# A change to a kernel

A Trainium2 kernel in raw Bass. Each change is traced through the code before it is run; then its result is given, and at the end why.

## The inputs

From the reference program:

~~~python
kernel_name = 'mk_recurrent_d1_jaxref_r4_c4e8fe'
_drawn_inputs = setup_inputs
def setup_inputs(seed: int=0):
    np.random.seed(seed)
    _w = jnp.asarray
    def _L0_attn_setup():
        import jax, jax.numpy as jnp
        import numpy as np
        B, N, E = (4, 1024, 512)
        H_DIM = 512
        HEADS = 16
        DH = H_DIM // HEADS
        LN_EPS = 1e-05
        def _heads(t):
            b, n, _ = t.shape
            return t.reshape(b, n, HEADS, DH).transpose(0, 2, 1, 3)
        def _layernorm(x, g, b):
            mu = jnp.mean(x, axis=-1, keepdims=True)
            var = jnp.mean(jnp.square(x - mu), axis=-1, keepdims=True)
            return (x - mu) * jax.lax.rsqrt(var + LN_EPS) * g + b
        key = jax.random.key(seed)
        ks = jax.random.split(key, 10)
        s = 1.0 / np.sqrt(E)
        so = 1.0 / np.sqrt(H_DIM)
        return {'x': jax.random.normal(ks[0], (B, N, E), jnp.float32), 'Wqk': jax.random.normal(ks[1], (E, H_DIM), jnp.float32) * s, 'bqk': jnp.zeros((H_DIM,), jnp.float32), 'Wv': jax.random.normal(ks[2], (E, H_DIM), jnp.float32) * s, 'bv': jnp.zeros((H_DIM,), jnp.float32), 'Wu': jax.random.normal(ks[3], (E, H_DIM), jnp.float32) * s, 'bu': jnp.zeros((H_DIM,), jnp.float32), 'Wo': jax.random.normal(ks[4], (H_DIM, E), jnp.float32) * so, 'bo': jnp.zeros((E,), jnp.float32), 'ln_g': jnp.ones((H_DIM,), jnp.float32), 'ln_b': jnp.zeros((H_DIM,), jnp.float32)}
    _L0_attn_in = _L0_attn_setup()
    def _L0_ffn_setup():
        import jax, jax.numpy as jnp
        import numpy as np
        DIM_IN = 512
        DIM_HIDDEN = 2048
        key = jax.random.key(seed)
        k_x, k_g, k_u, k_d = jax.random.split(key, 4)
        s_in = 1.0 / np.sqrt(DIM_IN)
        s_hid = 1.0 / np.sqrt(DIM_HIDDEN)
        x = jax.random.normal(k_x, (4, 512, DIM_IN), dtype=jnp.float32)
        w_gate = jax.random.uniform(k_g, (DIM_HIDDEN, DIM_IN), jnp.float32, -s_in, s_in)
        w_up = jax.random.uniform(k_u, (DIM_HIDDEN, DIM_IN), jnp.float32, -s_in, s_in)
        w_down = jax.random.uniform(k_d, (DIM_IN, DIM_HIDDEN), jnp.float32, -s_hid, s_hid)
        return {'x': x, 'w_gate': w_gate, 'w_up': w_up, 'w_down': w_down}
    _L0_ffn_in = _L0_ffn_setup()
    _d = {'L0_attn_x': _L0_attn_in['x'], 'L0_attn_Wqk': _L0_attn_in['Wqk'], 'L0_attn_bqk': _L0_attn_in['bqk'], 'L0_attn_Wv': _L0_attn_in['Wv'], 'L0_attn_bv': _L0_attn_in['bv'], 'L0_attn_Wu': _L0_attn_in['Wu'], 'L0_attn_bu': _L0_attn_in['bu'], 'L0_attn_Wo': _L0_attn_in['Wo'], 'L0_attn_bo': _L0_attn_in['bo'], 'L0_attn_ln_g': _L0_attn_in['ln_g'], 'L0_attn_ln_b': _L0_attn_in['ln_b'], 'L0_ffn_w_gate': _L0_ffn_in['w_gate'], 'L0_ffn_w_up': _L0_ffn_in['w_up'], 'L0_ffn_w_down': _L0_ffn_in['w_down']}
    _x0 = _d['L0_attn_x']
    _d['L0_attn_x'] = jax.random.normal(jax.random.fold_in(jax.random.key(seed), 1), (1, 2048, 512), dtype=_x0.dtype)
    del _x0
    return _d
def setup_inputs(seed=0):
    import zlib
    import numpy as np
    out = dict(_drawn_inputs(seed))
    spreads = {'L0_attn_bqk': (0.0, 0.458),
     'L0_attn_bv': (0.0, 0.569),
     'L0_attn_bu': (0.0, 0.8),
     'L0_attn_bo': (0.0, 0.8),
     'L0_attn_ln_g': (1.0, 0.6),
     'L0_attn_ln_b': (0.0, 0.8)}
    factors = {}
    for name, (base, spread) in spreads.items():
        noise = np.random.default_rng([zlib.crc32(name.encode()), seed]).standard_normal(out[name].shape)
        drawn = base * np.exp(spread * noise) if base else spread * noise
        out[name] = jnp.asarray(drawn.astype(out[name].dtype))
    for name, factor in factors.items():
        out[name] = (out[name] * factor).astype(out[name].dtype)
    return out
~~~

## The kernel

This version passes the check below. Parts that the changes do not touch are left out, as marked.

~~~python
from contextlib import ExitStack
import numpy as np
import concourse.bass as bass
from concourse import mybir
from concourse.alu_op_type import AluOpType as ALU
ACT = mybir.ActivationFunctionType
F32 = mybir.dt.float32
F32R = mybir.dt.float32r
P = 128
TILE = 512
EPS = 1e-5
WARM_UP, WARM_UP_X = 20, 9
# ... lines 13 to 17 left out
def build(nc, x, xT, w_in, w_down, w_v, w_o, bqk, bu, bo, ln_g, ln_b, bv, outT):
    N, D = x.shape
    NT = N // TILE
    NB = TILE // P
    NK = D // P
    NCP = w_down.shape[0]
    NG = w_in.shape[0]
    OP = 2 * P
    SLOT = N_PROD * OP
    assert D == TILE and NT == 4 and NB == 4 and NK == 4 and NG == 2 * NCP + 4
    K0, U0, GATE0 = 0, 2, 4
    LAST = 2 * NG - 1
    ctx = ExitStack()
    with ctx:
        def sb(name, shape, dt=F32):
            return ctx.enter_context(nc.sbuf_tensor(name, shape, dt))
        def sem(name):
            return ctx.enter_context(nc.semaphore(name))
        def scratch(name, shape):
            return nc.dram_tensor(name, shape, F32).ap()
        q_dram = scratch("q_dram", (NT, P, NK, TILE))
        u_dram = scratch("u_dram", (NT, P, NK, TILE))
        y_dram = scratch("y_dram", (NT, P, NK, TILE))
        g_dram = scratch("g_dram", (2, P, NK, TILE))
        xb_hi = [sb(f"xb{j}_hi", [P, NK, TILE], F32R) for j in range(2)]
        xb_lo = [sb(f"xb{j}_lo", [P, NK, TILE], F32R) for j in range(2)]
        xt_hi = sb("xt_hi", [P, 8, TILE], F32R)
        xt_lo = sb("xt_lo", [P, 8, TILE], F32R)
        wop_hi = sb("wop_hi", [P, 2 * SLOT], F32R)
        wop_lo = sb("wop_lo", [P, 2 * SLOT], F32R)
        wd_hi = sb("wd_hi", [P, 2, TILE], F32R)
        wd_lo = sb("wd_lo", [P, 2, TILE], F32R)
        h_hi = sb("h_hi", [P, 4, TILE], F32R)
        h_lo = sb("h_lo", [P, 4, TILE], F32R)
        raw = sb("raw", [P, 4, TILE])
        raw_down = sb("raw_down", [P, 2, TILE])
        wsum = sb("wsum", [P, 4, OP])
        p1 = sb("p1", [P, TILE])
        u2 = sb("u2", [P, TILE])
        u3 = sb("u3", [P, TILE])
        g = sb("g", [P, 4, TILE])
        hb = sb("hb", [P, 4, TILE])
        f = sb("f", [P, 8, TILE])
        ra = sb("ra", [P, 8, TILE])
        rb = sb("rb", [P, 8, TILE])
        kvblk = sb("kvblk", [P, NK, P])
# ... lines 64 to 71 stand in the diff
        half = sb("half", [P, NB])
        bv_all = u3
        BQK, BU, BO, LNG, LNB = range(5)
        bank = [ctx.enter_context(nc.psum_tensor(f"bank{b}", [P, TILE], F32)) for b in range(8)]
        BA, BB, BC, BD = range(4)
        consts_loaded = sem("consts_loaded")
        bv_loaded = sem("bv_loaded")
        x_loaded = [[sem(f"x{j}_loaded{b}") for b in range(NB)] for j in range(2)]
        w_loaded = [sem(f"w_loaded{j}") for j in range(2)]
# ... lines 81 to 85 left out
        xt_loaded = [sem(f"xt_loaded{t}") for t in range(NT)]
        wo_loaded = sem("wo_loaded")
        q_stored = [sem(f"q_stored{j}") for j in range(2)]
        u_stored = [sem(f"u_stored{j}") for j in range(2)]
        g_stored = sem("g_stored")
        y_stored = sem("y_stored")
# ... lines 92 to 102 stand in the diff
        z_normal = sem("z_normal")
        tr_ready = sem("tr_ready")
        x_copied = sem("x_copied")
# ... lines 106 to 116 left out
        w_split = sem("w_split")
# ... lines 118 to 121 left out
        u2_done = sem("u2_done")
        u3_done = sem("u3_done")
        c11_done = sem("c11_done")
        c22_done = sem("c22_done")
        c21_done = sem("c21_done")
        c12_done = sem("c12_done")
# ... lines 128 to 142 left out
        o_ready = sem("o_ready")
# ... lines 144 to 157 left out
        def nat(i):
            return half_of(f if i < 2 else rb, i % 2)
# ... lines 160 to 169 left out
        def v_ring(p):
            return (NG + 1) * p
        def parts(r, n):
            return 4 * r + n + (r > 0) + (r > NG + 1)
# ... lines 174 to 179 left out
        def wv_of(tensor, p, k, columns=slice(0, TILE)):
            at = k * TILE if p == 0 else 2 * SLOT - (k + 1) * TILE
            return tensor[:, at + columns.start:at + columns.stop]
        V_PIECES = [[(0, slice(0, TILE)), (1, slice(0, TILE)), (2, slice(0, TILE)), (3, own), (3, spill)]
                    for own, spill in ((slice(0, OP), slice(OP, TILE)), (slice(OP, TILE), slice(0, OP)))]
        def raw_slot(r):
            return raw[:, 2 * (r % 2):2 * (r % 2) + 2, :]
        def raw_of(gamma):
            return raw_slot(ring(gamma))
        def raw_v(p, k):
            return raw_slot(v_ring(p) + k // 2)[:, k % 2, :]
# ... lines 191 to 205 left out
        def gate(p, c):
            return NG * p + GATE0 + 2 * c
        def up(p, c):
            return gate(p, c) + 1
# ... lines 210 to 214 left out
            return (4 if t == 2 else 0) + m
        def prods(gamma, n=N_PROD):
# ... lines 217 to 232 stand in the diff
                r = ring(gamma)
                sp.wait_ge(w_split, parts(r, 0) if gamma % NG == 0 else parts(r - 2, 4))
                sp.dma_start(raw_of(gamma), w_in[gamma % NG]).then_inc(w_loaded[r % 2], 16)
# ... lines 236 to 244 left out
            def store_u(p, g_):
                sp.wait_ge(u_done, 6 * p + 3 * (g_ + 1))
                sp.wait_ge(c11_done, group(p, U0 + g_) + 1)
                for j in range(2):
                    sp.dma_start(u_dram[2 * p + j][:, 2 * g_:2 * g_ + 2, :], (hb, g)[g_][:, j::2, :])\
# ... lines 250 to 257 stand in the diff
                             (cols[:, BO, :], bo), (cols[:, LNG, :], ln_g), (cols[:, LNB, :], ln_b)):
                sp.dma_start(dst, src).then_inc(consts_loaded, 16)
# ... lines 260 to 262 left out
            for p in range(2):
# ... lines 264 to 269 left out
                load_raw(gate(p, 0))
# ... lines 271 to 274 left out
                for c in range(NCP):
                    if c < NCP - 1:
# ... lines 277 to 283 stand in the diff
                        load_raw(group(1, K0 + 1))
                    load_down(NCP * p + c + 1)
                    if p == 0 and c == 1:
# ... lines 287 to 289 left out
                        load_x(2)
                        load_x(3)
                    if p == 1 and c == 0:
                        sp.wait_ge(kv_added, 1 + NT)
# ... lines 294 to 298 left out
                    if p == 1 and c % 2 == 0 and 2 <= c <= 6:
                        s = c // 2
                        sp.wait_ge(o_ready, NB * s)
# ... lines 302 to 306 left out
            sp.wait_ge(w_split, parts(ring(LAST), 4))
            sp.dma_start(raw[:, :, :], w_o).then_inc(wo_loaded, 16)
            sp.wait_ge(o_ready, NB * NT)
            sp.dma_start(y_fp32(0), y_dram[0]).then_inc(y_loaded[0], 16)
            sp.wait_ge(h_done, 3 * 2 * NCP)
            sp.wait_ge(c11_done, LAST + 1)
# ... lines 313 to 320 left out
            def store_out(t, m, done, n):
                sp.wait_ge(done, n)
# ... lines 323 to 325 left out
            sp.wait_ge(zt_ready, NK * NT)
            sp.dma_start(gate_of(1), g_dram[1]).then_inc(g_loaded[1], 16)
            sp.wait_ge(y_done, NK * NT)
# ... lines 329 to 333 left out
            for t in range(1, NT - 1):
                for m in range(NK):
                    store_out(t, m, out_done_pool, NK * t + m + 1)
            for m in range(NK):
                store_out(NT - 1, m, out_done_dve, m + 1)
# ... lines 339 to 347 stand in the diff
                if gamma >= 1:
                    pool.wait_ge(w_split, parts(ring(gamma - 1), 4))
                pool.tensor_tensor(wsum[:, 0, :], c1[:, 0:OP], c1[:, OP:2 * OP], ALU.add).then_inc(s_sum, 1)
                pool.tensor_tensor(wsum[:, 2, :], c0[:, 0:OP], c1[:, 0:OP], ALU.subtract).then_inc(s_sum, 1)
                pool.wait_ge(s_sum, 4 * gamma + 1)
                pool.tensor_tensor(wsum[:, 1, :], wsum[:, 0, :], c0[:, 0:OP], ALU.subtract).then_inc(s_sum, 1)
                pool.wait_ge(s_sum, 4 * gamma + 3)
                pool.tensor_tensor(wsum[:, 3, :], c0[:, OP:2 * OP], wsum[:, 1, :], ALU.subtract).then_inc(s_sum, 1)
            def weight_los(gamma, which=range(4)):
# ... lines 357 to 359 left out
                for n in which:
                    src, op, ops = operands[n]
                    pool.wait_ge(w_hi, parts(ring(gamma), n + 1))
                    pool.tensor_tensor(wop(wop_lo, gamma, op, ops), src, f32(wop(wop_hi, gamma, op, ops)), ALU.subtract)\
                        .then_inc(w_split, 1)
            def weights(gamma):
# ... lines 366 to 373 stand in the diff
            def down_los(C):
                for u in range(2):
                    pool.wait_ge(d_hi, 2 * C + u + 1)
                    pool.tensor_tensor(wd_lo[:, u, :], raw_down[:, u, :], f32(wd_hi[:, u, :]), ALU.subtract)\
                        .then_inc(d_split, 1)
            def token_sums(p):
                b21, b12, b22 = (two(ra, o) for o in (1, 2, 3))
                pool.wait_ge(x_copied, 2 * NB * (p + 1))
                pool.tensor_tensor(two(rb, T3), b22, b12, ALU.subtract).then_inc(t_sum_pool, 1)
                pool.wait_ge(t_sum_dve, 2 * p + 2)
                pool.tensor_tensor(two(rb, T4), b21, two(rb, T2), ALU.subtract).then_inc(t_sum_pool, 1)
            pool.memset(half[:, :], -0.5).then_inc(half_ready, 1)
            pool.memset(ident[:, :], 0.0).then_inc(ident_zeroed, 1)
            pool.wait_ge(ident_zeroed, 1)
# ... lines 388 to 395 stand in the diff
            for p in range(2):
                if p == 0:
# ... lines 398 to 405 left out
                weights(gate(p, 1))
                for c in range(1, NCP):
                    weights(up(p, c))
                    if c < NCP - 1:
                        weights(gate(p, c + 1))
                    elif p == 0:
                        token_sums(1)
                        wv_los(1)
                    down_los(NCP * p + c)
                    if p == 0 and c in (3, 5):
                        power(2 + c // 4)
                    if p == 1 and c % 2 == 1:
                        power(NT + c // 2)
            for k in range(NK):
                pool.wait_ge(wo_hi, k + 1)
                pool.tensor_tensor(wo_of(wop_lo, k), raw[:, k, :], f32(wo_of(wop_hi, k)), ALU.subtract)\
                    .then_inc(wo_split, 1)
            for t in range(NT - 1):
                pool.wait_ge(xt_loaded[t], 16)
                for m in range(NK):
                    pool.wait_ge(s_taken, NK * t + m + 1)
                    pool.tensor_tensor(residual(t)[:, m, :], gate_of(t)[:, m, :], residual(t)[:, m, :], ALU.add)\
                        .then_inc(out_done_pool, 1)
        @block.scalar
        def _(act):
            def weight_his(gamma, which=range(4)):
                if gamma > LAST:
# ... lines 433 to 441 left out
                if 0 in which:
                    act.wait_ge(w_loaded[r % 2], 16 * raw_loads(r))
# ... lines 444 to 449 left out
                if 1 in which:
# ... lines 451 to 453 left out
                if 2 in which:
# ... lines 455 to 459 left out
                if 3 in which:
# ... lines 461 to 463 left out
            def wv_his(p, which=range(5)):
                r = v_ring(p)
                for n in which:
                    k, part = V_PIECES[p][n]
                    if n in (0, 2):
                        act.wait_ge(w_loaded[(r + k // 2) % 2], 16 * (1 if p == 0 else raw_loads(r - 2 + k // 2) + 1))
                    if p == 1 and n == 0:
                        act.wait_ge(prod_done, prods(gate(0, NCP - 1)))
                    if p == 1 and n == len(V_PIECES[p]) - 1:
                        act.wait_ge(prod_done, prods(up(0, NCP - 1), 6))
                    act.activation(wv_of(wop_hi, p, k, part), raw_v(p, k)[:, part], ACT.Copy).then_inc(w_hi, 1)
# ... lines 475 to 480 left out
            def x_normals(i):
                act.wait_ge(ln_shift, i)
                for b in range(NB):
                    act.activation(nat(i)[:, b, :], nat(i)[:, b, :], ACT.Identity, bias=shift[:, b:b + 1],
                                   scale=rstd[:, b:b + 1]).then_inc(x_normal, 1)
            def x_copy(i, b):
                tokens = slice(b * P, (b + 1) * P)
                act.wait_ge(tr_ready, NB * i + b + 1)
# ... lines 489 to 496 stand in the diff
                    act.activation(xb_hi[i][:, :, tokens], half_of(ra, i)[:, :, tokens], ACT.Copy).then_inc(x_hi, 1)
            def x_op_his(which):
                for n in which:
# ... lines 500 to 502 left out
                    else:
                        act.wait_ge(x_copied, NB * NT)
# ... lines 505 to 512 left out
                        act.wait_ge(t_sum_pool, 2 * p + (1 if op == T3 else 2))
                    act.activation(two(xt_hi, op), two(rb, op), ACT.Copy).then_inc(t_hi, 1)
            def v_silus(i, blocks):
# ... lines 516 to 528 stand in the diff
                act.wait_ge(prod_done, prods(gamma, 1))
                if gamma >= 1:
                    act.wait_ge(u2_done, gamma)
                act.activation(p1[:, :], bank[BA][:, :], ACT.Copy).then_inc(p1_done, 1)
            def k_elus(p, j, meanwhile):
# ... lines 534 to 538 left out
                act.activation(kq[0][:, 2 * j, :], bank[BA][:, :], ACT.Identity, bias=cols[:, BQK, 2 * j:2 * j + 1])\
                   .then_inc(c11_done, 1)
# ... lines 541 to 544 left out
                for n, (i, done) in enumerate(((BLOCK_22, c22_done), (BLOCK_11, c11_done), (BLOCK_21, c21_done),
                                               (BLOCK_12, c12_done))):
                    if n == 3:
                        meanwhile()
                    act.wait_ge(done, gamma + 1)
# ... lines 550 to 552 left out
            def u_silus(p, j):
                gamma = group(p, U0 + j)
                home = (hb, g)[j]
                def in_place(i, done):
                    act.wait_ge(done, gamma + 1)
# ... lines 558 to 563 left out
                act.activation(home[:, BLOCK_11, :], bank[BA][:, :], ACT.Silu, bias=cols[:, BU, 2 * j:2 * j + 1])\
                   .then_inc(c11_done, 1)
                in_place(BLOCK_21, c21_done)
                in_place(BLOCK_12, c12_done)
# ... lines 568 to 576 left out
            def gate_silus(gamma):
                def in_place(i, done):
                    act.wait_ge(done, gamma + 1)
# ... lines 580 to 584 left out
                act.activation(g[:, BLOCK_11, :], bank[BA][:, :], ACT.Silu).then_inc(c11_done, 1)
                in_place(BLOCK_21, c21_done)
                in_place(BLOCK_12, c12_done)
            def h_his(C, gamma):
                if C >= 1:
                    act.wait_ge(f_ready, 8 * C)
                def rounded(i, done, n):
                    act.wait_ge(done, n)
# ... lines 593 to 608 left out
            def wo_his(ks):
                act.wait_ge(wo_loaded, 16)
                for k in ks:
                    act.wait_ge(prod_done, prods(gate(1, NCP - 1)) if k < NK - 1 else prods(LAST, 6))
                    act.activation(wo_of(wop_hi, k), raw[:, k, :], ACT.Copy).then_inc(wo_hi, 1)
            def y_his(t):
                if t < NT - 1:
                    act.wait_ge(y_loaded[t], 16)
                else:
                    act.wait_ge(y_done, NK * NT)
                act.wait_ge(prod_done, prods(LAST, (3, 5, 7, 6)[t]))
                for m in range(NK):
                    act.activation(y_part(xb_hi, xt_hi, t)[:, m, :], y_fp32(t)[:, m, :], ACT.Copy).then_inc(y_hi, 1)
            for p in range(2):
                if p == 1:
                    t_his(1)
                    for b in range(NB):
                        v_silus(2, range(b, b + 1))
                    v_silus(3, range(0, NB))
# ... lines 628 to 630 left out
                    snapshot(group(1, K0))
                else:
                    weight_his(group(0, K0), range(3, 4))
                    snapshot(group(0, K0))
                    v_silus(1, range(3, NB))
                    weight_his(group(0, K0 + 1))
                k_elus(p, 0, lambda: snapshot(group(p, K0 + 1)))
                weight_his(group(p, U0))
                k_elus(p, 1, lambda: snapshot(group(p, U0)))
# ... lines 640 to 642 left out
                snapshot(group(p, U0 + 1))
                weight_his(gate(p, 0))
                u_silus(p, 1)
                k_nats(2 * p + 1)
                snapshot(gate(p, 0))
                weight_his(up(p, 0))
                down_his(NCP * p)
                gate_silus(gate(p, 0))
                weight_his(gate(p, 1))
                snapshot(up(p, 0))
# ... lines 653 to 661 stand in the diff
                        wo_his(range(0, NK - 1))
                    else:
# ... lines 664 to 670 left out
                    snapshot(up(p, c))
# ... lines 672 to 674 left out
                    if p == 0 and c == NCP - 1:
                        x_op_his(range(1, 2))
                        wv_his(1, range(0, 4))
                        x_op_his(range(2, 3))
# ... lines 679 to 686 stand in the diff
            y_his(2)
# ... lines 688 to 722 stand in the diff
                    tokens = slice(b * P, (b + 1) * P)
                    dve.tensor_tensor(xb_lo[i][:, :, tokens], half_of(ra, i)[:, :, tokens], f32(xb_hi[i][:, :, tokens]),
                                      ALU.subtract).then_inc(x_split, 1)
            def x_op_los(n):
                j, o = ((1, 0), (0, 0), (0, 1), (1, 1))[n]
                dve.wait_ge(x_hi, 2 * NB + n + 1)
                dve.tensor_tensor(xb_lo[j][:, 2 * o:2 * o + 2, :], two(ra, 2 * j + o), f32(xb_hi[j][:, 2 * o:2 * o + 2, :]),
                                  ALU.subtract).then_inc(x_split, 1)
            def token_sums(p):
                b11, b12, b22 = (two(ra, o) for o in (0, 2, 3))
                dve.wait_ge(x_copied, 2 * NB * (p + 1))
                dve.tensor_tensor(two(rb, T1), b12, b11, ALU.subtract).then_inc(t_sum_dve, 1)
                dve.wait_ge(t_sum_dve, 2 * p + 1)
                dve.tensor_tensor(two(rb, T2), b22, two(rb, T1), ALU.subtract).then_inc(t_sum_dve, 1)
            def t_los(p, which=range(4)):
                for n in which:
                    op = (T2, T3, T1, T4)[n]
                    dve.wait_ge(t_hi, 4 * p + n + 1)
                    dve.tensor_tensor(two(xt_lo, op), two(rb, op), f32(two(xt_hi, op)), ALU.subtract).then_inc(t_split, 1)
            def v_biases(i, blocks):
                for b in blocks:
# ... lines 744 to 760 stand in the diff
            v_biases(0, range(3, NB))
            x_los(1, range(1, NB))
# ... lines 763 to 772 left out
            def u_sums(gamma, meanwhile=None):
                dve.wait_ge(p1_done, gamma + 1)
                if gamma >= 1:
                    dve.wait_ge(c12_done, gamma)
                dve.wait_ge(prod_done, prods(gamma, 2))
                dve.tensor_tensor(u2[:, :], bank[BB][:, :], p1[:, :], ALU.add).then_inc(u2_done, 1)
                if meanwhile:
                    meanwhile()
                dve.wait_ge(u2_done, gamma + 1)
                dve.wait_ge(prod_done, prods(gamma, 3))
                dve.tensor_tensor(u3[:, :], bank[BD][:, :], u2[:, :], ALU.add).then_inc(u3_done, 1)
            def c22(gamma, dst, bias=None):
                dve.wait_ge(u3_done, gamma + 1)
                dve.wait_ge(prod_done, prods(gamma, 4))
                block_sum(dst, BC, u3, bias).then_inc(c22_done, 1)
            def c21(gamma, dst, bias=None):
                dve.wait_ge(prod_done, prods(gamma, 6))
                block_sum(dst, BD, u2, bias).then_inc(c21_done, 1)
            def c12(gamma, dst, bias=None):
                dve.wait_ge(prod_done, prods(gamma, 7))
                block_sum(dst, BC, u2, bias).then_inc(c12_done, 1)
            def block_sum(dst, psum, u, bias):
                if bias is None:
                    return dve.tensor_tensor(dst, bank[psum][:, :], u[:, :], ALU.add)
                return dve.scalar_tensor_tensor(out=dst, in0=bank[psum][:, :], scalar=bias, in1=u[:, :],
                                                op0=ALU.add, op1=ALU.add)
# ... lines 799 to 828 left out
            def kv_add(t):
# ... lines 830 to 832 left out
                for j in range(P // DH):
                    own = slice(j * DH, (j + 1) * DH)
                    add = dve.tensor_tensor(kvblk[own, :, own], kvblk[own, :, own], kv[own, :, own], ALU.add)
                add.then_inc(kv_added, 1)
            def h_product(C, gamma, i):
                if i == BLOCK_11:
                    dve.wait_ge(c11_done, gamma)
                    dve.wait_ge(prod_done, prods(gamma, 5))
                    dve.tensor_tensor(hb[:, i, :], bank[BA][:, :], g[:, i, :], ALU.mult).then_inc(c11_done, 1)
                    return
                n, done = {BLOCK_22: (1, c22_done), BLOCK_21: (2, c21_done), BLOCK_12: (3, c12_done)}[i]
                dve.wait_ge(gate_done, 3 * C + n)
                dve.wait_ge(done, gamma + 1)
                dve.tensor_tensor(hb[:, i, :], hb[:, i, :], g[:, i, :], ALU.mult).then_inc(h_done, 1)
            def h_lo_part(C, n, i):
                dve.wait_ge(h_rounded, 4 * C + n)
                dve.tensor_tensor(h_lo[:, i, :], hb[:, i, :], f32(h_hi[:, i, :]), ALU.subtract).then_inc(h_split, 1)
# ... lines 850 to 891 left out
            def f_add(C, n):
                dve.wait_ge(f_ready, 8 * C + n + 1)
                source = bank[4 + n % NK][:, :]
                if C % NCP == 0:
                    dve.tensor_copy(f[:, n, :], source).then_inc(f_added, 1)
                else:
                    dve.tensor_tensor(f[:, n, :], f[:, n, :], source, ALU.add).then_inc(f_added, 1)
            def o_block(b):
                return bank[4 + b][:, :]
            def y_products(s):
                dve.wait_ge(u_loaded, 16 * (s + 1))
                for m in range(NK):
                    dve.wait_ge(zg_done, NK * s + m + 1)
                    dve.tensor_tensor(half_of(ra, 1)[:, m, :], half_of(ra, 1)[:, m, :], half_of(rb, 1)[:, m, :], ALU.mult)\
                       .then_inc(y_done, 1)
            def y_los(t, which=range(NK)):
                for m in which:
                    dve.wait_ge(y_hi, NK * t + m + 1)
                    dve.tensor_tensor(y_part(xb_lo, xt_lo, t)[:, m, :], y_fp32(t)[:, m, :],
                                      f32(y_part(xb_hi, xt_hi, t)[:, m, :]), ALU.subtract).then_inc(y_split, 1)
            def s_take(t, m):
# ... lines 913 to 917 left out
                dve.scalar_tensor_tensor(out=gate_of(t)[:, m, :], in0=bank[s_bank(t, m)][:, :],
                                         scalar=cols[:, BO, m:m + 1], in1=gate_of(t)[:, m, :],
                                         op0=ALU.add, op1=ALU.mult).then_inc(s_taken, 1)
            for p in range(2):
# ... lines 922 to 939 left out
                u_sums(gate(p, 0))
                gate_blocks(gate(p, 0))
# ... lines 942 to 944 left out
                for c in range(1, NCP):
                    C = NCP * p + c
                    u_sums(gate(p, c))
                    gate_blocks(gate(p, c))
# ... lines 949 to 959 stand in the diff
                    if C == NCP - 1:
                        up_blocks_before_v(C, up(p, c))
                    elif C == 2 * NCP - 1:
                        up_blocks_at_end(C, up(p, c))
# ... lines 964 to 970 stand in the diff
                            dve.wait_ge(zt_ready, NK * s)
                        else:
                            for j in range(2):
                                dve.wait_ge(q_stored[j], 32)
                        z_apply(NT + s, o_block, half_of(rb, 0))
            for n in range(8):
# ... lines 977 to 983 stand in the diff
                s_take(1, m)
            y_los(3)
            for m in range(NK):
                s_take(2, m)
            dve.wait_ge(xt_loaded[NT - 1], 16)
            for m in range(NK):
                s_take(NT - 1, m)
                dve.wait_ge(s_taken, NK * (NT - 1) + m + 1)
                dve.tensor_tensor(residual(NT - 1)[:, m, :], gate_of(NT - 1)[:, m, :], residual(NT - 1)[:, m, :], ALU.add)\
                   .then_inc(out_done_dve, 1)
        @block.tensor
        def _(pe):
            def product(out, w, a, first, last, onto=False):
                pe.matmul(out, w[0], a[0], start=first, stop=False, skip_group_check=onto)
                pe.matmul(out, w[0], a[1], start=False, stop=False, skip_group_check=onto)
                return pe.matmul(out, w[1], a[0], start=False, stop=last, skip_group_check=onto)
# ... lines 1000 to 1007 stand in the diff
                    elif i >= 2:
                        pe.wait_ge(f_added, 8 * (2 * i - 1) + NK + b + 1)
                    pe.wait_ge(x_normal, NB * i + b + 1)
                    for k in range(NK):
                        last = pe.transpose(out[:, k * P:(k + 1) * P], nat(i)[:, b, k * P:(k + 1) * P], ident[:, :])
                    last.then_inc(tr_ready, 1)
            def project_v(i, b):
                p, j = i // 2, i % 2
                if p == 0:
                    pe.wait_ge(x_split, NB * i + b + 1)
                else:
                    pe.wait_ge(x_split, 2 * NB + 3 + j)
                if i % 2 == 1:
                    pe.wait_ge(v_biased, NB * (i - 1) + b + 1)
                elif i == 2:
                    pe.wait_ge(f_added, 8 * (NCP - 2) + NK + b + 1)
                tokens = slice(b * P, (b + 1) * P)
                for k in range(NK):
                    if j == 0 and b == 0:
                        pe.wait_ge(w_split, parts(v_ring(p), k + 1 + k // 3))
                    last = product(bank[4 + b][:, :], (xb_hi[j][:, k, tokens], xb_lo[j][:, k, tokens]),
                                   (wv_of(wop_hi, p, k), wv_of(wop_lo, p, k)), k == 0, k == NK - 1)
# ... lines 1030 to 1037 stand in the diff
            def one_product(gamma, n, psum, op, xo, first):
                pe.wait_ge(w_split, parts(ring(gamma), (1, 2, 3, 2, 1, 4, 3)[n]))
                operand_ready(gamma, n)
                w_his, w_los = wop(wop_hi, gamma, op), wop(wop_lo, gamma, op)
                x_his, x_los = op_of(xb_hi, xt_hi, xo), op_of(xb_lo, xt_lo, xo)
                for k in range(2):
                    block = slice(k * P, (k + 1) * P)
                    done = product(bank[psum][:, :], (w_his[:, block], w_los[:, block]), (x_his[:, k, :], x_los[:, k, :]),
                                   first and k == 0, k == 1, not first)
                done.then_inc(prod_done, 1)
            def run_group(gamma):
                pe.wait_ge(c11_done, gamma)
# ... lines 1050 to 1052 left out
                one_product(gamma, 0, BA, A11, 0, True)
                pe.wait_ge(u2_done, gamma)
                one_product(gamma, 1, BB, S2, 1, True)
                pe.wait_ge(c21_done, gamma)
                one_product(gamma, 2, BD, S3, 2, True)
                pe.wait_ge(c12_done, gamma)
                one_product(gamma, 3, BC, S1, 3, True)
                pe.wait_ge(p1_done, gamma + 1)
                one_product(gamma, 4, BA, A12, 4, False)
                pe.wait_ge(u3_done, gamma + 1)
                one_product(gamma, 5, BD, A22, 5, False)
                pe.wait_ge(c22_done, gamma + 1)
                one_product(gamma, 6, BC, S4, 6, False)
            def transpose_k(t):
# ... lines 1067 to 1069 left out
                elif t == 2:
# ... lines 1071 to 1089 left out
            def project_down(C):
                c = C % NCP
                for n in range(8):
# ... lines 1093 to 1097 left out
                    elif C == NCP - 1 and n < NK:
                        pe.wait_ge(v_biased, NB * (NT - 1) + n + 1)
# ... lines 1100 to 1108 left out
                    for u in range(2):
                        i = 2 * u + t
                        block = slice(m * P, (m + 1) * P)
# ... lines 1112 to 1114 left out
            def attend(s, C):
                pe.wait_ge(kv_added, 1 + NT)
                pe.wait_ge(q_loaded, 16 * (s + 1))
                for b in range(NB):
# ... lines 1119 to 1122 left out
                    last.then_inc(o_ready, 1)
            def transpose_z(s, C):
                pe.wait_ge(z_normal, NB * (s + 1))
                for m in range(NK):
                    pe.wait_ge(f_added, 8 * C + NK + m + 1)
                    for b in range(NB):
                        last = pe.transpose(bank[4 + m][:, b * P:(b + 1) * P], half_of(rb, 0)[:, b, m * P:(m + 1) * P],
# ... lines 1130 to 1141 stand in the diff
                else:
                    pe.wait_ge(s_taken, 2 * NK)
                y = [(y_part(xb_hi, xt_hi, t)[:, k, :], y_part(xb_lo, xt_lo, t)[:, k, :]) for k in range(NK)]
                wo = [[(wo_of(wop_hi, k)[:, m * P:(m + 1) * P], wo_of(wop_lo, k)[:, m * P:(m + 1) * P])
                       for m in range(NK)] for k in range(NK)]
                if t == 0:
# ... lines 1148 to 1154 stand in the diff
                    return
                pe.wait_ge(y_split, NK * (t + 1))
                for m in range(NK):
# ... lines 1158 to 1170 stand in the diff
                run_group(group(p, U0))
                transpose_k(2 * p)
# ... lines 1173 to 1175 left out
                run_group(gate(p, 0))
                accumulate_kv(2 * p + 1)
                run_group(up(p, 0))
                for c in range(1, NCP):
                    C = NCP * p + c
                    run_group(gate(p, c))
# ... lines 1182 to 1191 left out
            transpose_z(NT - 1, 2 * NCP - 1)
            for t in range(1, NT):
# ... lines 1194 to 1231 left out
~~~

## The check

Each version is built for the chip and then run in the instruction-level simulator with its race detector on. The run must end, and the outputs must be finite and agree with the reference within bounds. A version can fail by a data race, a semaphore race, a deadlock, NaN or inf, wrong values, a read of memory that it has not written, or a refusal by the build. The simulator fills memory that was never written with NaN and refuses most reads of bytes that still belong to an earlier tile. The race detector takes semaphore waits and drains, with what follows from them, as order. Queue order serves between TensorE's matmuls and transposes, except in the row-tile case below; on another engine it does not order a compute instruction's write after an earlier compute instruction's read, whatever the distance. It also counts as data races, when nothing orders them, two engines on one PSUM bank and 32-partition quadrant, reads included; two matmuls from different row tiles of one tiling mode into one bank and quadrant; and two Pool instructions in which different Q7 cores both read or both write the same 16 partitions, the cores being counted from each operand's start partition. A wait on an engine's compute instruction covers its earlier compute instructions. Most reads of SBUF or PSUM bytes last written under another tensor's name are refused, padding included.

## Change 1, to the kernel above

~~~diff
--- before.py
+++ after.py
@@ -64,8 +64,7 @@
         cols = sb("cols", [P, 5, NK])
         ident = sb("ident", [P, P])
         stats = sb("stats", [P, NB, 6])
-        mean, mean_sum, mean_dif, dev_sum, var_in, var_out = (
-            sb(name, [P, NB]) for name in ("mean", "mean_sum", "mean_dif", "dev_sum", "var_in", "var_out"))
+        moments = sb("moments", [P, NB, 2])
         shift = sb("shift", [P, NB])
         veps = sb("veps", [P, NB])
         rstd = sb("rstd", [P, NB])
@@ -92,11 +91,10 @@
         out_stored = sem("out_stored")
         ident_zeroed = sem("ident_zeroed")
         ident_ready = sem("ident_ready")
+        ln_stats = sem("ln_stats")
+        ln_moments = sem("ln_moments")
+        ln_veps = sem("ln_veps")
         half_ready = sem("half_ready")
-        ln_stats = sem("ln_stats")
-        ln_halves = sem("ln_halves")
-        ln_terms = sem("ln_terms")
-        ln_veps = sem("ln_veps")
         ln_rstd = sem("ln_rstd")
         ln_shift = sem("ln_shift")
         x_normal = sem("x_normal")
@@ -217,16 +215,17 @@
             return N_PROD * gamma + n
         @block.sync
         def _(sp):
-            def load_x(i):
-                for b in range(NB):
+            def load_half_wv(r, n):
+                sp.dma_start(raw_slot(r + n), w_v[:, 2 * n:2 * n + 2, :]).then_inc(w_loaded[(r + n) % 2], 16)
+            def load_x(i, blocks=range(NB)):
+                for b in blocks:
                     sp.dma_start(nat(i)[:, b, :], x[i * TILE + b * P:i * TILE + (b + 1) * P, :])\
                       .then_inc(x_loaded[i % 2][b], 16)
-            def load_wv(p):
-                r = v_ring(p)
+            def load_wv_again():
+                r = v_ring(1)
                 for n in range(2):
-                    if p == 1:
-                        sp.wait_ge(w_split, parts(r - 2 + n, 4))
-                    sp.dma_start(raw_slot(r + n), w_v[:, 2 * n:2 * n + 2, :]).then_inc(w_loaded[(r + n) % 2], 16)
+                    sp.wait_ge(w_split, parts(r - 2 + n, 4))
+                    load_half_wv(r, n)
             def load_raw(gamma):
                 if gamma > LAST:
                     return
@@ -250,8 +249,11 @@
                       .then_inc(u_stored[g_], 16)
             def load_bv():
                 sp.dma_start(bv_all[:, :], bv.partition_broadcast(P)).then_inc(bv_loaded, 16)
-            load_x(0)
-            load_wv(0)
+            load_x(0, range(0, 1))
+            load_half_wv(0, 0)
+            load_x(0, range(1, 2))
+            load_half_wv(0, 1)
+            load_x(0, range(2, NB))
             load_bv()
             load_x(1)
             for dst, src in ((cols[:, BQK, :], bqk), (cols[:, BU, :], bu),
@@ -277,7 +279,7 @@
                         load_raw(gate(p, c + 1))
                         load_raw(up(p, c + 1))
                     elif p == 0:
-                        load_wv(1)
+                        load_wv_again()
                         load_raw(group(1, K0))
                         sp.wait_ge(c22_done, up(0, c) + 1)
                         load_bv()
@@ -339,9 +341,10 @@
             sp.wait_ge(out_stored, 16 * NK * NT)
         @block.gpsimd
         def _(pool):
-            def power(n):
-                pool.wait_ge(ln_veps, n + 1)
-                pool.tensor_tensor(rstd[:, :], veps[:, :], half[:, :], ALU.pow).then_inc(ln_rstd, 1)
+            def power(n, blocks=slice(0, NB)):
+                pool.wait_ge(ln_veps, NB * n + blocks.stop)
+                pool.tensor_tensor(rstd[:, blocks], veps[:, blocks], half[:, blocks], ALU.pow)\
+                    .then_inc(ln_rstd, blocks.stop - blocks.start)
             def weight_sums(gamma):
                 c0, c1 = raw_of(gamma)[:, 0, :], raw_of(gamma)[:, 1, :]
                 pool.wait_ge(w_loaded[ring(gamma) % 2], 16 * raw_loads(ring(gamma)))
@@ -366,8 +369,9 @@
                 if gamma <= LAST:
                     weight_sums(gamma)
                     weight_los(gamma)
-            def wv_los(p):
-                for n, (k, part) in enumerate(V_PIECES[p]):
+            def wv_los(p, which=range(5)):
+                for n in which:
+                    k, part = V_PIECES[p][n]
                     pool.wait_ge(w_hi, parts(v_ring(p), n + 1))
                     pool.tensor_tensor(wv_of(wop_lo, p, k, part), raw_v(p, k)[:, part], f32(wv_of(wop_hi, p, k, part)),
                                        ALU.subtract).then_inc(w_split, 1)
@@ -388,8 +392,13 @@
             pool.affine_select(out=ident[:, :], in_=ident[:, :], compare_op=ALU.not_equal, fill=1.0,
                                base=0, pattern=[[-1, P]], channel_multiplier=1).then_inc(ident_ready, 1)
             pool.wait_ge(half_ready, 1)
-            power(0)
-            wv_los(0)
+            power(0, slice(0, 1))
+            wv_los(0, range(0, 1))
+            power(0, slice(1, 2))
+            wv_los(0, range(1, 3))
+            power(0, slice(2, 3))
+            power(0, slice(3, 4))
+            wv_los(0, range(3, 5))
             power(1)
             weight_sums(group(0, K0))
             weight_los(group(0, K0), range(0, 3))
@@ -489,8 +498,8 @@
                 act.activation(half_of(ra, i % 2)[:, :, tokens],
                                bank[(b if i < 2 else 4 + b)][:, :].rearrange("p (k n) -> p k n", k=NK), ACT.Copy)\
                    .then_inc(x_copied, 1)
-            def x_parts(i):
-                for b in range(NB):
+            def x_parts(i, blocks=range(NB)):
+                for b in blocks:
                     tokens = slice(b * P, (b + 1) * P)
                     x_copy(i, b)
                     act.wait_ge(x_copied, NB * i + b + 1)
@@ -516,13 +525,14 @@
                 for b in blocks:
                     act.wait_ge(v_biased, NB * i + b + 1)
                     act.activation(v_home(i)[:, b, :], v_home(i)[:, b, :], ACT.Silu).then_inc(v_done, 1)
-            wv_his(0)
-            x_parts(0)
+            wv_his(0, range(0, 2))
+            x_parts(0, range(0, 1))
+            wv_his(0, range(2, 5))
+            x_parts(0, range(1, NB))
             x_normals(1)
+            x_parts(1)
             weight_his(group(0, K0), range(0, 3))
-            v_silus(0, range(0, 2))
-            x_parts(1)
-            v_silus(0, range(2, NB))
+            v_silus(0, range(0, NB))
             t_his(0)
             v_silus(1, range(0, 3))
             def snapshot(gamma):
@@ -653,9 +663,11 @@
                 h_his(NCP * p, up(p, 0))
                 for c in range(1, NCP):
                     C = NCP * p + c
+                    snapshot(gate(p, c))
                     weight_his(up(p, c))
-                    snapshot(gate(p, c))
                     gate_silus(gate(p, c))
+                    if p == 0 and c in (4, 6):
+                        x_normals(c // 2)
                     if c < NCP - 1:
                         weight_his(gate(p, c + 1))
                     elif p == 1:
@@ -679,8 +691,6 @@
                         wv_his(1, range(4, 5))
                         x_op_his(range(3, 4))
                     h_his(C, up(p, c))
-                    if p == 0 and c in (3, 5):
-                        x_normals(2 + c // 4)
             y_his(1)
             zgs(NT - 1)
             f_silus(1)
@@ -688,35 +698,46 @@
             y_his(3)
         @block.vector
         def _(dve):
-            def ln_stats_of(n, source, arrived):
+            def ln_block(b, source):
+                dve.bn_stats(stats[:, b, :], source).then_inc(ln_stats, 1)
+            def ln_moments_of(n, b):
+                dve.wait_ge(ln_stats, NB * n + b + 1)
+                dve.bn_aggr(moments[:, b, :], stats[:, b, :]).then_inc(ln_moments, 1)
+            def ln_veps_of(n, blocks):
+                dve.wait_ge(ln_moments, NB * n + blocks.stop)
+                dve.tensor_scalar(veps[:, blocks], moments[:, blocks, 1], EPS, None, ALU.add)\
+                   .then_inc(ln_veps, blocks.stop - blocks.start)
+            def ln_scale_of(n, source, arrived):
                 for b in range(NB):
                     arrived(b)
-                    dve.bn_stats(stats[:, b, :], source(b)).then_inc(ln_stats, 1)
-                mean_e, dev_e, mean_o, dev_o = (stats[:, :, i] for i in (1, 2, 4, 5))
-                dve.wait_ge(ln_stats, NB * (n + 1))
-                dve.tensor_tensor(mean_sum[:, :], mean_e, mean_o, ALU.add).then_inc(ln_halves, 1)
-                dve.tensor_tensor(mean_dif[:, :], mean_e, mean_o, ALU.subtract).then_inc(ln_halves, 1)
-                dve.tensor_tensor(dev_sum[:, :], dev_e, dev_o, ALU.add).then_inc(ln_halves, 1)
-                dve.wait_ge(ln_halves, 3 * (n + 1))
-                dve.tensor_scalar(mean[:, :], mean_sum[:, :], 0.5, None, ALU.mult).then_inc(ln_terms, 1)
-                dve.tensor_scalar(var_in[:, :], dev_sum[:, :], 1.0 / D, EPS, ALU.mult, ALU.add).then_inc(ln_terms, 1)
-                dve.scalar_tensor_tensor(out=var_out[:, :], in0=mean_dif[:, :], scalar=0.25, in1=mean_dif[:, :],
-                                         op0=ALU.mult, op1=ALU.mult).then_inc(ln_terms, 1)
-                dve.wait_ge(ln_terms, 3 * (n + 1))
-                dve.tensor_tensor(veps[:, :], var_in[:, :], var_out[:, :], ALU.add).then_inc(ln_veps, 1)
+                    ln_block(b, source(b))
+                for b in range(NB):
+                    ln_moments_of(n, b)
+                ln_veps_of(n, slice(0, NB))
             def z_apply(n, source, dst):
-                dve.wait_ge(ln_rstd, n + 1)
+                dve.wait_ge(ln_rstd, NB * (n + 1))
                 for b in range(NB):
-                    dve.tensor_scalar(dst[:, b, :], source(b), mean[:, b:b + 1], rstd[:, b:b + 1],
+                    dve.tensor_scalar(dst[:, b, :], source(b), moments[:, b, 0:1], rstd[:, b:b + 1],
                                       ALU.subtract, ALU.mult).then_inc(z_normal, 1)
-            def x_stats(i):
-                if i >= 2:
-                    dve.wait_ge(x_normal, NB * i)
-                ln_stats_of(i, lambda b: nat(i)[:, b, :], lambda b: dve.wait_ge(x_loaded[i % 2][b], 16 * (i // 2 + 1)))
-            def x_shift(i):
-                dve.wait_ge(ln_rstd, i + 1)
-                dve.scalar_tensor_tensor(out=shift[:, :], in0=mean[:, :], scalar=-1.0, in1=rstd[:, :],
+            def x_shift(n, blocks):
+                dve.wait_ge(ln_rstd, NB * n + blocks.stop)
+                dve.scalar_tensor_tensor(out=shift[:, blocks], in0=moments[:, blocks, 0], scalar=-1.0, in1=rstd[:, blocks],
                                          op0=ALU.mult, op1=ALU.mult).then_inc(ln_shift, 1)
+            def x_scale_of(i):
+                dve.wait_ge(x_normal, NB * i)
+                ln_scale_of(i, lambda b: nat(i)[:, b, :],
+                            lambda b: dve.wait_ge(x_loaded[i % 2][b], 16 * (i // 2 + 1)))
+            def x_moments(i, b):
+                dve.wait_ge(x_loaded[i][b], 16)
+                if i == 1:
+                    dve.wait_ge(x_normal, NB)
+                ln_block(b, nat(i)[:, b, :])
+                ln_moments_of(i, b)
+                ln_veps_of(i, slice(b, b + 1))
+            def x_normal_block(b):
+                dve.wait_ge(ln_rstd, b + 1)
+                dve.tensor_scalar(nat(0)[:, b, :], nat(0)[:, b, :], moments[:, b, 0:1], rstd[:, b:b + 1],
+                                  ALU.subtract, ALU.mult).then_inc(x_normal, 1)
             def x_los(i, blocks):
                 for b in blocks:
                     dve.wait_ge(x_hi, NB * i + b + 1)
@@ -744,17 +765,23 @@
                     dve.wait_ge(v_ready, NB * i + b + 1)
                     dve.tensor_tensor(v_home(i)[:, b, :], bank[4 + b][:, :], bv_all[:, :], ALU.add).then_inc(v_biased, 1)
             dve.memset(kvblk[:, :, :], 0.0).then_inc(kv_added, 1)
-            x_stats(0)
-            dve.wait_ge(ln_rstd, 1)
-            for b in range(NB):
-                dve.tensor_scalar(nat(0)[:, b, :], nat(0)[:, b, :], mean[:, b:b + 1], rstd[:, b:b + 1],
-                                  ALU.subtract, ALU.mult).then_inc(x_normal, 1)
-            x_los(0, range(0, 2))
-            dve.wait_ge(x_normal, NB)
-            x_stats(1)
+            x_moments(0, 0)
+            x_normal_block(0)
+            x_moments(0, 1)
+            x_los(0, range(0, 1))
+            x_normal_block(1)
+            x_moments(0, 2)
+            x_moments(0, 3)
+            x_normal_block(2)
+            x_los(0, range(1, 2))
+            x_normal_block(3)
+            x_moments(1, 0)
+            x_moments(1, 1)
             x_los(0, range(2, 3))
-            x_shift(1)
+            x_moments(1, 2)
+            x_moments(1, 3)
             x_los(0, range(3, NB))
+            x_shift(1, slice(0, NB))
             dve.wait_ge(bv_loaded, 16)
             v_biases(0, range(0, 3))
             x_los(1, range(0, 1))
@@ -949,11 +976,11 @@
                     for n in range(8):
                         f_add(C - 1, n)
                     if p == 0 and c in (3, 5):
-                        x_stats(2 + c // 4)
+                        x_scale_of(2 + c // 4)
                     if p == 0 and c == NCP - 1:
                         token_sums(1)
                     if p == 1 and c % 2 == 1:
-                        ln_stats_of(NT + c // 2, o_block, lambda b: dve.wait_ge(o_ready, NB * (c // 2) + b + 1))
+                        ln_scale_of(NT + c // 2, o_block, lambda b: dve.wait_ge(o_ready, NB * (c // 2) + b + 1))
                     if p == 1 and c % 2 == 0:
                         y_products(c // 2 - 1)
                     u_sums(up(p, c))
@@ -964,7 +991,7 @@
                     else:
                         up_blocks(C, up(p, c))
                     if p == 0 and c in (3, 5):
-                        x_shift(2 + c // 4)
+                        x_shift(2 + c // 4, slice(0, NB))
                     if p == 1 and c % 2 == 1:
                         s = c // 2
                         if s >= 1:
@@ -977,7 +1004,8 @@
                 f_add(2 * NCP - 1, n)
                 if n < NK:
                     s_take(0, n)
-            y_los(1)
+                else:
+                    y_los(1, range(n - NK, n - NK + 1))
             y_products(NT - 1)
             y_los(2)
             for m in range(NK):
@@ -1000,8 +1028,8 @@
             def keep_warm(products):
                 for _ in range(products):
                     pe.matmul(bank[7][:, 0:P], ident[:, :], ident[:, :], start=True, stop=True)
-            def transpose_x(i):
-                for b in range(NB):
+            def transpose_x(i, blocks=range(NB)):
+                for b in blocks:
                     out = bank[(b if i < 2 else 4 + b)]
                     if i == 1:
                         pe.wait_ge(x_copied, b + 1)
@@ -1030,8 +1058,6 @@
                 last.then_inc(v_ready, 1)
             pe.wait_ge(ident_ready, 1)
             keep_warm(WARM_UP)
-            transpose_x(0)
-            keep_warm(WARM_UP_X)
             def operand_ready(gamma, n):
                 if gamma % NG == K0:
                     pe.wait_ge(t_split, 4 * (gamma // NG) + (0, 1, 2, 3, 3, 4, 4)[n])
@@ -1130,12 +1156,7 @@
                                             ident[:, :])
                     last.then_inc(zt_ready, 1)
             def project_out(t):
-                if t == 0:
-                    pe.wait_ge(c11_done, LAST + 1)
-                    pe.wait_ge(u2_done, LAST + 1)
-                    pe.wait_ge(c21_done, LAST + 1)
-                    pe.wait_ge(c12_done, LAST + 1)
-                elif t == 1:
+                if t == 1:
                     pe.wait_ge(s_taken, NK)
                 elif t == 2:
                     pe.wait_ge(zg_done, NK * NT)
@@ -1148,7 +1169,9 @@
                     for k in range(NK):
                         pe.wait_ge(wo_split, k + 1)
                         pe.wait_ge(y_split, k + 1)
-                        for m in range(NK):
+                        for m, done in ((BA, c11_done), (BB, u2_done), (BD, c21_done), (BC, c12_done)):
+                            if k == 0:
+                                pe.wait_ge(done, LAST + 1)
                             last = product(bank[s_bank(t, m)][:, :], wo[k][m], y[k], k == 0, k == NK - 1)
                             if k == NK - 1:
                                 last.then_inc(s_ready, 1)
@@ -1158,13 +1181,24 @@
                     for k in range(NK):
                         last = product(bank[s_bank(t, m)][:, :], wo[k][m], y[k], k == 0, k == NK - 1)
                     last.then_inc(s_ready, 1)
+            transpose_x(0, range(0, 1))
+            keep_warm(WARM_UP_X)
+            transpose_x(0, range(1, 2))
+            project_v(0, 0)
+            transpose_x(0, range(2, 3))
+            project_v(0, 1)
+            transpose_x(0, range(3, NB))
+            project_v(0, 2)
+            transpose_x(1, range(0, 2))
+            project_v(0, 3)
+            transpose_x(1, range(2, NB))
+            for b in range(NB):
+                project_v(1, b)
             for p in range(2):
-                for i in (2 * p, 2 * p + 1):
-                    for b in range(NB):
-                        if i == 0 and b == NB - 1:
-                            transpose_x(1)
-                        project_v(i, b)
                 if p == 1:
+                    for i in (2, 3):
+                        for b in range(NB):
+                            project_v(i, b)
                     project_down(NCP - 1)
                 run_group(group(p, K0))
                 run_group(group(p, K0 + 1))
~~~

### Trace

1. Hunks in order.
- Six LN scratch tensors become `moments` [P, NB, 2]. `ln_halves` and `ln_terms` go, and `ln_moments` comes.
- Sync: `load_half_wv`, `load_x(i, blocks)`, and a new order for the first loads.
- Pool: `power(n, blocks)` counts `ln_veps` and `ln_rstd` per block. `wv_los` takes `which`.
- ACT: `wv_his(0)` and `x_parts(0)` are interleaved, `x_parts(1)` precedes `weight_his`, `snapshot(gate)` precedes `weight_his(up)`, and `x_normals(2)`/`(3)` move to c = 4 and 6.
- DVE: `bn_aggr`, a per-block start, and `y_los(1)` interleaved with `f_add`.
- PE: transposes and V projections are interleaved. `project_out(0)` waits per bank and visits banks 0, 1, 3, 2.

2. Operands and arithmetic. The old code formed (dev_e + dev_o)/D plus 0.25·(mean difference)², so `stats` holds mean and count times variance for each half. `bn_aggr(moments[:, b, :], stats[:, b, :])` merges six numbers into mean and variance. `moments[:, blocks, 1]` is [P, n] with step 2, matching `veps[:, blocks]`. `moments[:, b, 0:1]` is a [P, 1] scalar, which the Trainium skill allows on VectorE. All is fp32 in SBUF. Each `moments` column pair is written before it is read through the `ln_moments` wait. Space shrinks.

3. Counts. Block b of tile 0: `ln_stats` b+1, `ln_moments` b+1, `ln_veps` b+1 (one each). `power(0, slice(b, b+1))` waits for b+1 and lifts `ln_rstd` to b+1, and `x_normal_block(b)` waits for b+1. Tile 1 reaches `ln_veps` 8; `power(1)` waits 4+4 = 8 and adds 4, so `ln_rstd` is 8, as `x_shift(1)` needs. Round 7 ends at 32, and `z_apply(7)` waits for 32. These agree.

4. Does tile 1 overwrite tile 0's statistics too early? `x_moments(1, b)` waits `x_normal` >= 4, which follows all four `x_normal_block` reads of `moments` and `rstd`. It also covers every earlier DVE instruction, so the `bn_aggr` reads of `stats` are done. Pool's reads of `veps` precede `ln_rstd` 4, which those blocks waited for. `power(1)` writes `rstd` only after `ln_veps` 8, behind that same wait. Ordered.

5. Later rounds. `x_scale_of(2)` waits `x_normal` >= 8, hence ACT's `x_normals(1)` and `ln_shift` 1. `x_scale_of(3)` waits for 12, supplied by ACT at c = 4, before DVE needs it at c = 5. In `ln_scale_of(4)`, `stats` was last read before `ln_moments` 16, which DVE awaited itself. The read of `moments` by `x_shift(3)` precedes later DVE increments such as `u2_done`, which DVE waits on at c = 6. `z_apply(s)` reads are covered likewise before the next round.

6. Does the opening deadlock?
- DVE does moments 0 and Pool gives `ln_rstd` 1. `x_normal` 1 lets PE transpose block 0.
- ACT has first done `wv_his(0, range(0, 2))`, which needs only `w_loaded[0]` 16. It then does x block 0, giving `x_hi` 1.
- DVE `x_los(0, 0)` proceeds. Pool needs `w_hi` 1 before `power(0, slice(1, 2))`; it is there, so `ln_rstd` 2 follows.
- Pool's pieces 1 and 2 need `w_hi` 2 and 3. ACT has 2 already and issues the third after `x_parts(0, range(0, 1))`. `ln_rstd` 3 and 4 follow.
- `project_v(0, 0)` needs `x_split` 1 and `w_split` 1, 2, 3, 5 for k = 0..3. Piece 5 comes after the last `power(0)`, whose `ln_veps` 4 precedes `x_normal_block(2)` on DVE. No cycle.

7. Middle of the opening. `x_los(0, 2)` needs `x_hi` 3, hence the transpose of block 2, which sits behind `project_v(0, 0)` only. `x_los(0, 3)` needs the transpose behind `project_v(0, 1)`, which needs `x_split` 2, issued earlier on DVE. Then `x_shift(1)` needs `ln_rstd` 8 and ACT's `x_normals(1)` follows. PE transposes tile 1 blocks 0 and 1 after `project_v(0, 2)`, so `v_biases(0, range(0, 3))` is served. `x_los(1, 0)` needs `x_hi` 5, available without `project_v(0, 3)`. That projection needs `x_split` 4, already made. `v_biases(0, 3)` then passes. It ends.

8. PSUM at the start. Tile 1's transpose into `bank[b]` waits `x_copied` b+1. Projections use banks 4 to 7. `keep_warm` writes bank 7 before `project_v(0, 3)`, all on TensorE. `project_v(1, b)` waits `x_split` 5..8, implying `x_copied` 5..8, so the first group's write to bank 0 is behind ACT's read.

9. The ACT moves. `x_parts(1)` now precedes `weight_his(group(0, K0), range(0, 3))` and does not need it: tile 1's transposes wait for `x_copied` and `x_normal` and stand behind `project_v(0, b)`, which needs `x_split` 1 to 4 and `w_split` up to 5. `snapshot(gate(p, c))` needs product 0 of that gate group and `u2_done` from the previous group, neither depending on `up`'s weights. `x_normals(2)` at c = 4 waits for `ln_shift` 2 from c = 3. PE's transpose waits for `f_added` 29 and up, DVE work done at c = 4, and `run_group(gate(p, c))` is issued first, so `gate_silus` can finish. The exact transpose and copy calls are left out.

10. `project_out(0)`: does each bank get its right guard? Bank 0 was last read for `c11_done`, 1 for `u2_done`, 3 for `c21_done`, 2 for `c12_done`. Each wait at k = 0 precedes the first matmul there. `s_bank(0, m)` is m. Correct.

11. The completion order is now 0, 1, 3, 2, so `s_ready` 3 means bank 3, not 2. Would `s_take(0, 2)` read bank 2 early? Its wait is left out, and a plain m+1 count would be 3. But `s_take(0, n)` follows `f_add(2 * NCP - 1, n)`, which waits `f_ready` of the last down projection. If PE issues `project_out(0)` before `project_down(2 * NCP - 1)`, that wait covers every output matmul, since matmuls complete in program order. The call order is left out. The explicit guards on `c12_done` and `c21_done` would be redundant after a down projection that needs the finished h, which points to `project_out(0)` coming first. The point stays open but leans safe.

12. `y_los(1, m)` between `f_add` 4..7 needs `y_hi` 5..8. ACT's `y_his(1)` waits for a load and `prods(LAST, 5)`; no printed wait needs `f_added` beyond n = 3. Sync's part lines are left out. No cycle in what is printed.

13. Weighing: the LN restructuring and the opening close. The riskiest new access is the read of bank 2 by `s_take(0, 2)` after the reordered `s_ready`. It is closed by `dve.wait_ge(f_ready, 8 * C + n + 1)` if the output projection is issued before the last down projection. A data race there is the chief alternative; the forecast is a pass.

Verdict before the run: it passes the check (chance of passing: 74 in 100).

### Result

The version deadlocked.

~~~text
DeadlockException: Deadlock detected!
simulate(): machine quiescent with 22 timeline(s) still parked — deadlock:
  core 0 I-1073: parked on SemWait { wait: SyncWait { sync_type: semaphore, id: 190, ant_name: Some("s_taken"), wait_mode: sem_ge_imm, wait_value: Some(1), wait_reg: None }, receive_overhead_ns: 35 }
  core 0 I-2259: parked on SemWait { wait: SyncWait { sync_type: semaphore, id: 182, ant_name: Some("zt_ready"), wait_mode: sem_ge_imm, wait_value: Some(13), wait_reg: None }, receive_overhead_ns: 8 }
[cut]
~~~

## Trying a fix

The message, cut after two of 22 parked timelines, shows one wait for `s_taken` 1, which fits Pool's first residual addition, and one for `zt_ready` 13, likely ACT's `zgs(NT - 1)`. Change 1 removed the `t == 0` branch of `project_out`, so `t == 0` now falls into `else` and waits for `s_taken` 2·4 = 8. `s_taken` is 0: `s_take(0, 0)` needs the output products, which PE issues only after that wait. PE never reaches the last `transpose_z`, so `zt_ready` stays at 12. The per-bank waits already guard `t == 0`. The repair has to keep the wait for 8 at `t == 3` only, which reuses the banks of `t == 1`. Narrowing `else` does that; restoring the four old waits would undo the intended split.

~~~diff
--- before.py
+++ after.py
@@ -1161,5 +1161,5 @@
                 elif t == 2:
                     pe.wait_ge(zg_done, NK * NT)
-                else:
+                elif t == NT - 1:
                     pe.wait_ge(s_taken, 2 * NK)
                 y = [(y_part(xb_hi, xt_hi, t)[:, k, :], y_part(xb_lo, xt_lo, t)[:, k, :]) for k in range(NK)]
~~~

With `t == 0` free of the wait, PE fills each bank behind its own guard, `s_take(0, m)` can run, and `t == 3` still waits for 8. The risk is what the deadlock hid: the order 0, 1, 3, 2 makes `s_ready` 3 mean bank 3, so bank 2's read rests on the `f_ready` wait and a left-out call order. `s_take(0, 0)` before `f_add` 1 suggests that the output products come first. A pass is expected. Chance of passing: 88 in 100.

The patched version passed the check.

The run confirms that keeping the wait for `s_taken` 8 off t = 0 lets the kernel end, correct and free of detected races; it was not run on a chip. The patch cures the fault, adds no order and gives up nothing of the change. The forecast's order of output and down projections, a guess at left-out calls, is not proven by the pass, nor is any hunk by itself. The account of `zt_ready` 12 also rests on left-out lines: the call of `project_out(0)` before the last `transpose_z`, and the wait inside `s_take`, are not printed.

## Why change 1 failed

The deciding rule is Python's: a closing `else:` takes every value that the earlier branches leave, so deleting a branch hands its value, and the wait there, to the `else:`. Before the change `if t == 0:` kept t = 0 away from a wait for 8 in `s_taken`, which cannot be met until the results of `project_out(0)` and `project_out(1)` have been taken. A chip would hang too: the Trainium skill's page on debugging hangs lists unsatisfiable semaphore waits as a usual cause (not run).

The trace in hindsight. Step 10 is right about the bank guards but stopped short. It asked only whether each bank had its guard in `for m, done in ((BA, c11_done), ...)` and never evaluated the branch chain for t = 0. The diff prints `if t == 1:` and `elif t == 2:`, and the kernel listing prints the closing `else:` with `pe.wait_ge(s_taken, 2 * NK)`. Running t = 0, 1, 2, 3 through the chain sends both 0 and 3 to that wait.

Step 1 shares the omission: it lists the new per-bank waits but not the inherited one. Step 12's "No cycle in what is printed" holds at most for the `y_los(1)` waits that it examined. Its "no printed wait needs `f_added` beyond n = 3" is false: `transpose_z(NT - 1, 2 * NCP - 1)` waits for `8 * C + NK + m + 1`, which is n = 4 to 7, although this wait is not the fault. Step 13 then forecast a pass on that basis.

Step 11's possible early read of bank 2 was left open. The patched version keeps the 0, 1, 3, 2 order and passes the check with its race detector on, so that was not a fault found there.

To carry over. When a change deletes a branch of an `if`/`elif`/`else` chain that holds semaphore waits, run every value of the selector through the remaining chain. Check that the wait inherited through `else` can be met before the work it now precedes.
